# A change to a kernel

A Trainium2 kernel in raw Bass. Each change is traced through the code before it is run; then its result is given, and at the end why.

## The inputs

The reference program's inputs, by name, type and shape:

~~~text
L0_attn_x: float32 [4, 512, 128]
L0_attn_W_in: float32 [128, 512]
L0_attn_conv_w: float32 [256, 1, 4]
L0_attn_conv_b: float32 [256]
L0_attn_W_x: float32 [256, 40]
L0_attn_W_dt: float32 [8, 256]
L0_attn_b_dt: float32 [256]
L0_attn_A_log: float32 [256, 16]
L0_attn_D: float32 [256]
L0_attn_W_out: float32 [256, 128]
L0_ffn_gate_w: float32 [128, 32]
L0_ffn_gate_bias: float32 [32]
L0_ffn_shared_gate_w: float32 [128, 256]
L0_ffn_shared_down_w: float32 [128, 128]
L0_ffn_expert_gate_w: float32 [32, 128, 128]
L0_ffn_expert_down_w: float32 [32, 64, 128]
L1_attn_wq: float32 [128, 128]
L1_attn_wk: float32 [128, 128]
L1_attn_wv: float32 [128, 128]
L1_attn_wo: float32 [128, 128]
L1_attn_Aq: float32 [128, 8]
L1_attn_Bq: float32 [8, 128]
L1_attn_Av: float32 [128, 8]
L1_attn_Bv: float32 [8, 128]
L1_ffn_w_gate: int32 [384, 128]
L1_ffn_w_up: int32 [384, 128]
L1_ffn_w_down: int32 [128, 384]
~~~

## The kernel

This version passes the check below. Parts that the changes do not touch are left out, as marked.

~~~python
from contextlib import ExitStack
import numpy as np
import concourse.bass as bass
from concourse import mybir
F32 = mybir.dt.float32
BF16 = mybir.dt.bfloat16
I32 = mybir.dt.int32
U32 = mybir.dt.uint32
ALU = mybir.AluOpType
ACT = mybir.ActivationFunctionType
AX_X = mybir.AxisListType.X
P = 128
BATCH, SEQ = 4, 512
TILES = BATCH * SEQ // P
TPB = SEQ // P
HALVES = 2
STATES = 16
TAPS = 4
PAD = TAPS - 1
DT_RANK = 8
BC = 2 * STATES
PARTS = 3
EXPERTS, TOPK, EH = 32, 4, 64
PAIRS = EXPERTS // 2
SHARED = PAIRS
EPS = 1e-5
# ... lines 27 to 32 stand in the diff
HIDDEN, HID_CHUNKS = 384, 3
LORA_R, LORA_SCALE = 8, 32.0 / 8.0
QUANT = 1.0 / 127.0
N_STORES = 6
QUADS = 4
PERIODS = 16
W_SLOTS, REP_SLOTS = 4, 3
SCALE = float(DH) ** -0.5
# ... lines 41 to 47 stand in the diff
    COMB = 4
    stats = sb("stats", [P, TILES, 6])
    mean_var = sb("mean_var", [P, TILES, 2])
# ... lines 51 to 70 left out
    LOW = BC
# ... lines 72 to 78 left out
    early_du = sb("du", [P, BATCH - 1, HALVES, SEQ])
    early_delta = sb("delta", [P, BATCH - 1, HALVES, SEQ])
    delta = [early_delta[:, b] for b in range(BATCH - 1)] + [T["last_delta"][:]]
    du = [early_du[:, b] for b in range(BATCH - 1)] + [T["last_du"][:]]
    zpos = du
    xtm, xnP, A = T["xtm"], T["xnP"], T["A"]
    u, sres, low = T["u"], T["sres"], T["low"]
    x_in = [sem(f"x_in{g}") for g in range(BATCH)]
    ident_in, small_in, win_in, proj_in = sem("ident_in"), sem("small_in"), sem("win_in"), sem("proj_in")
    eps_set, pads_set, a_ready, a_neg, tap_ready = (sem(n) for n in ("eps_set", "pads_set", "a_ready", "a_neg", "tap_ready"))
# ... lines 89 to 92 left out
    xi_ready, res_ready, u_ready, sres_ready, low_kept, low_ready, z_ready = (sem(n) for n in (
        "xi_ready", "res_ready", "u_ready", "sres_ready", "low_kept", "low_ready", "z_ready"))
    conv_step, conv_ready, conv0_ready, u0_ready = (sem(n) for n in ("conv_step", "conv_ready", "conv0_ready",
                                                                     "u0_ready"))
    abs_done, expz_done, softlog_ready, zpos_done, delta_ready, skip_ready = (
        sem(n) for n in ("abs_done", "expz_done", "softlog_ready", "zpos_done", "delta_ready", "skip_ready"))
    du_ready = sem("du_ready")
    c_out, comb_out, delta_out, du_out = T["c_out"], T["comb_out"], T["delta_out"], T["du_out"]
# ... lines 101 to 105 left out
    n_small, n_proj = len(small), len(proj)
    block = ctx.enter_context(nc.Block())
    @block.sync
    def _(sp):
# ... lines 110 to 112 left out
        sp.dma_start(T["ident"][:], D["ident"]).then_inc(ident_in, 16)
        load_x(1)
        sp.dma_start(W_in[:], D["W_in"]).then_inc(win_in, 16)
        sp.dma_start(taps[:], D["taps"]).then_inc(win_in, 16)
        load_x(2)
        load_x(3)
        for dst, name in proj:
            sp.dma_start(dst, D[name]).then_inc(proj_in, 16)
        for dst, src in T["expert_loads"]:
            sp.dma_start(dst, src).then_inc(T["experts_in"], 16)
        def store_c(b):
            sp.wait_ge(low_kept, b + 1)
            sp.dma_start(T["c_dram"][b], low[STATES:BC, b, :]).then_inc(c_out[min(b, 1)], 16)
        def store_scan(b):
            sp.wait_ge(delta_ready, b + 1)
            sp.dma_start(T["delta_dram"][b].rearrange("k p t -> p k t"), delta[b]).then_inc(delta_out[b], 16)
            sp.wait_ge(du_ready, b + 1)
            sp.dma_start(T["du_dram"][b].rearrange("k p t -> p k t"), du[b]).then_inc(du_out[b], 16)
        for dst, src in T["w1_loads"]:
            sp.dma_start(dst, src).then_inc(T["w1_in"], 16)
        store_c(0)
        sp.wait_ge(c_out[0], 16)
# ... lines 135 to 156 stand in the diff
            sp.wait_ge(delta_out[b], 16)
            sp.wait_ge(du_out[b], 16)
    @block.gpsimd
    def _(pool):
        nc.gpsimd.memset(eps[:], EPS).then_inc(eps_set, 1)
        nc.gpsimd.memset(xnP[:, :, 0:PAD], 0.0).then_inc(pads_set, 1)
        for dst, name in small:
            pool.dma_start(dst[:], D[name]).then_inc(small_in, 16)
        pool.wait_ge(proj_in, 16 * n_proj)
        pool.wait_ge(ident_in, 16)
        for k in range(HALVES):
            nc.gpsimd.tensor_tensor(T["skip_diag"][:, k, :], T["ident"][:], skip[:, k:k + 1].to_broadcast([P, P]),
                                    ALU.mult).then_inc(skip_ready, 1)
        pool.wait_ge(skip_ready, HALVES)
    @block.scalar
    def _(act):
# ... lines 173 to 181 left out
        def gates(b):
            act.wait_ge(conv0_ready, b + 1)
            nc.scalar.activation(u[:, b, 0, :], bank[:, XI, :], ACT.Silu, bias=conv_b[:, 0:1]).then_inc(u0_ready, 1)
            act.wait_ge(res_ready, b + 1)
            nc.scalar.activation(sres[:, b], bank[:, RES:RES + 2, :], ACT.Silu).then_inc(sres_ready, 1)
            act.wait_ge(conv_ready, b + 1)
            nc.scalar.activation(u[:, b, 1, :], conv[:], ACT.Silu, bias=conv_b[:, 1:2]).then_inc(u_ready, 1)
        def low_rank(b):
            act.wait_ge(low_ready, b + 1)
            nc.scalar.copy(low[:, b, :], bank[0:LOW + DT_RANK, BCB, :]).then_inc(low_kept, 1)
        def absolute(b):
            act.wait_ge(z_ready, b + 1)
            for k in range(HALVES):
                ins = nc.scalar.activation(delta[b][:, k, :], bank[:, Z + k, :], ACT.Abs, bias=b_dt[:, k:k + 1])
            ins.then_inc(abs_done, 1)
        def exponential(b):
            act.wait_ge(abs_done, b + 1)
            nc.scalar.activation(delta[b], delta[b], ACT.Exp, scale=-1.0).then_inc(expz_done, 1)
        def logarithm(b):
            act.wait_ge(expz_done, b + 1)
            nc.scalar.activation(delta[b], delta[b], ACT.Ln, bias=1.0).then_inc(softlog_ready, 1)
# ... lines 203 to 210 left out
        act.wait_ge(proj_in, 16 * n_proj)
        gates(0)
        act.wait_ge(logits_ready, 1)
# ... lines 214 to 238 stand in the diff
        def statistics(b):
            dve.wait_ge(x_in[b], 16)
            for n in range(b * TPB, (b + 1) * TPB):
# ... lines 242 to 245 left out
        def normalise(b):
# ... lines 247 to 250 left out
            for n in range(b * TPB, (b + 1) * TPB):
                last = nc.vector.tensor_scalar(xn[:, n, :], xtm[:, n, :], mean_var[:, n, 0:1], rstd[:, n:n + 1],
                                               ALU.subtract, ALU.mult)
            last.then_inc(xn_ready, 1)
# ... lines 255 to 264 left out
        def convolve(b):
            dve.wait_ge(xi_ready, b + 1)
            if not isinstance(b, int) or b > 0:
                dve.wait_ge(u_ready, b)
            xi = bank[:, XI + 1, :]
            nc.vector.tensor_scalar(conv[:], xi, tap_columns[:, TAPS - 1:TAPS], None, ALU.mult).then_inc(conv_step, 1)
            for back in range(1, TAPS):
                dve.wait_ge(conv_step, b * (TAPS - 1) + back)
                tap = TAPS - 1 - back
                nc.vector.scalar_tensor_tensor(
                    out=conv[:, back:], in0=xi[:, 0:SEQ - back], scalar=tap_columns[:, tap:tap + 1],
                    in1=conv[:, back:], op0=ALU.mult, op1=ALU.add
                ).then_inc(conv_step if back < TAPS - 1 else conv_ready, 1)
        def positive(b):
            dve.wait_ge(abs_done, b + 1)
            for k in range(HALVES):
                ins = nc.vector.tensor_scalar(zpos[b][:, k, :], bank[:, Z + k, :], b_dt[:, k:k + 1], 0.0,
                                              ALU.add, ALU.max)
            ins.then_inc(zpos_done, 1)
        dve.wait_ge(proj_in, 16 * n_proj)
        convolve(0)
        dve.wait_ge(small_in, 16 * n_small)
        dve.wait_ge(scores_ready, 1)
        bias = gate_bias[:].unsqueeze(1).to_broadcast([P, TILES, EXPERTS])
        nc.vector.tensor_tensor(biased[:], scores[:], bias, ALU.add).then_inc(route, 1)
# ... lines 290 to 299 left out
        iota_b = iota[:].unsqueeze(1).to_broadcast([P, TILES, EXPERTS])
        step = 2
        for k in range(TOPK):
            chosen = top_f[:, :, k:k + 1].to_broadcast([P, TILES, EXPERTS])
# ... lines 304 to 306 left out
            if k > 0:
                nc.vector.tensor_tensor(hit[:, 0], hit[:, 0], hit[:, 1], ALU.add).then_inc(route, 1)
                step += 1
# ... lines 310 to 315 stand in the diff
        dve.wait_ge(route, step + 2)
        nc.vector.reciprocal(winv[:], wsum[:]).then_inc(route, 1)
        dve.wait_ge(route, step + 3)
        by_batch = lambda t: t.rearrange("p (b n) e -> p b n e", n=TPB)
# ... lines 320 to 343 stand in the diff
        def turn(b):
            pe.wait_ge(xn_ready, b + 1)
            for n in range(TPB):
                last = nc.tensor.transpose(bank[:, TURN + b, n * P:(n + 1) * P], xn[:, b * TPB + n, :], T["ident"][:])
            last.then_inc(turned, 1)
        def in_proj(b, first):
            if not first:
                pe.wait_ge(conv_ready, b)
            nc.tensor.matmul(bank[:, XI + 1, :], W_in[:, P:2 * P], xnP[:, b, PAD:], start=True, stop=True
# ... lines 353 to 355 left out
            for tap in range(TAPS):
                mm = nc.tensor.matmul(bank[:, XI, :], W_tap[:, tap, :], xnP[:, b, tap:tap + SEQ],
                                      start=(tap == 0), stop=(tap == TAPS - 1))
            mm.then_inc(conv0_ready, 1)
            if not first:
                pe.wait_ge(sres_ready, b)
            for k in range(HALVES):
                mm = nc.tensor.matmul(bank[:, RES + k, :], W_in[:, (2 + k) * P:(3 + k) * P], xnP[:, b, PAD:],
                                      start=True, stop=True)
            mm.then_inc(res_ready, 1)
        def b_and_c(b, first):
# ... lines 367 to 369 left out
            for k in range(HALVES):
                mm = nc.tensor.matmul(bank[0:LOW + DT_RANK, BCB, :], W_x[:, k, :], u[:, b, k, :],
                                      start=(k == 0), stop=(k == 1))
            mm.then_inc(low_ready, 1)
        def z(b):
# ... lines 375 to 377 left out
            for k in range(HALVES):
                mm = nc.tensor.matmul(bank[:, Z + k, :], W_dt[LOW:, k * P:(k + 1) * P], low[LOW:, b, :],
# ... lines 380 to 392 left out
        for n in range(TILES):
            cols = slice(PAD + (n % TPB) * P, PAD + (n % TPB + 1) * P)
            last = nc.tensor.matmul(logits[:, n * EXPERTS:(n + 1) * EXPERTS], xnP[:, n // TPB, cols], gate_w[:],
# ... lines 396 to 406 left out
        for n in range(TPB):
            last = nc.tensor.transpose(bank[:, COMB, n * P:(n + 1) * P], comb[:, n, :, :].rearrange("p b e -> p (b e)"), T["ident"][:])
        last.then_inc(comb_turned, 1)
# ... lines 410 to 412 left out
def load_c(sp, T, b, q):
    src = T["c_dram"][b, 4 * q:4 * q + 4, :].unsqueeze(0).to_broadcast([32, 4, SEQ])
    sp.dma_start(T["c_rep"][:, q, :], src).then_inc(T["c_in"][q], 16)
def load_weights(sp, T, n):
    e = n // PERIODS * EXPERTS + n % PERIODS * 2
    src = T["comb_dram"][e:e + 2, :].unsqueeze(0).to_broadcast([EH, 2, SEQ])
    sp.dma_start(T["w_rep"][:, n % W_SLOTS, :], src).then_inc(T["w_in"][n % W_SLOTS], 16)
def rep_of(n):
    return n // 8 * 2 + n % 2
def load_rows(sp, T, r, name):
    b, half, gp, slot = r // 4, r // 2 % 2, r % 2, r % REP_SLOTS
    for g in range(2):
        rows = T[name + "_dram"][b, half, 64 * gp + 32 * g:64 * gp + 32 * g + 32, :]
        sp.dma_start(T[name + "_rep"][:, slot, g, :], rows.unsqueeze(1).to_broadcast([32, 4, SEQ])
                     ).then_inc(T[name + "_in"][slot], 16)
# ... lines 428 to 434 stand in the diff
    N, M = PERIODS, PERIODS + 1
    NN, NX = BATCH * PERIODS, BATCH * HALVES
    A_SLOTS, C_SLOTS, G_SLOTS = 6, 4, 5
    dA = sb("dA", [P, A_SLOTS, 2, SEQ])
    h = sb("h", [P, 2, 2, SEQ])
    hC = sb("hC", [P, C_SLOTS, 2, SEQ])
# ... lines 441 to 444 left out
    B_ready, g_ready, v_ready, down_done, sums_done = (sem(n) for n in (
        "B_ready", "g_ready", "v_ready", "down_done", "sums_done"))
# ... lines 447 to 452 stand in the diff
    def last_period(r):
        return r // 2 * 8 + 6 + r % 2
    @block.sync
    def _(sp):
        def next_delta(r):
            if REP_SLOTS <= r < 4 * BATCH:
                sp.wait_ge(dA_ready, last_period(r - REP_SLOTS) + 1)
                load_rows(sp, T, r, "delta")
        def next_du(r):
            if REP_SLOTS <= r < 4 * BATCH:
                sp.wait_ge(dBu_done, last_period(r - REP_SLOTS) + 1)
# ... lines 464 to 466 left out
        for n in range(1, NN):
            if n == N:
                sp.wait_ge(T["delta_out"][BATCH - 1], 16)
                sp.wait_ge(T["du_out"][BATCH - 1], 16)
# ... lines 471 to 485 left out
    def _(pe):
# ... lines 487 to 512 left out
        def down(x):
# ... lines 514 to 516 left out
            if i < SHARED:
                pe.wait_ge(weighted_done, b * N + i + 1)
                src = weighted[:, i % 2, :]
            else:
                pe.wait_ge(hidden_done, x + 1)
                src = hidden_shared[:]
            w = T["down"][:, i, :] if i < SHARED else T["shared_down"][:]
            nc.tensor.matmul(bank[:, O_BANK, :], w, src, start=(i == 0), stop=(i == SHARED)).then_inc(down_done, 1)
        def sums(m):
            if m < 0:
                return
            x, q = m // QUADS, m % QUADS
            if q == 0:
                if x > 0:
# ... lines 531 to 537 stand in the diff
            mm.then_inc(sums_done, 1)
        spread_b(0)
# ... lines 540 to 543 left out
        for n in range(NN):
            b, i, x = n // N, n % N, unit(n)
            if n == NN - 1:
# ... lines 547 to 565 left out
                    down(x - 2)
            if n % 4 == 2:
# ... lines 568 to 577 stand in the diff
            if n >= NN:
                return
            r = rep_of(n)
            act.wait_ge(T["delta_in"][r % REP_SLOTS], 32 * (r // REP_SLOTS + 1))
            if n >= A_SLOTS:
                act.wait_ge(scan_done, n - A_SLOTS + 1)
            for g in range(2):
                scale = A[:, n // 8 % 2, n % 8 // 2, 2 * (n % 2) + g:2 * (n % 2) + g + 1]
                ins = nc.scalar.activation(dA[:, n % A_SLOTS, g, g:], delta_rep[:, r % REP_SLOTS, g, g:], ACT.Exp,
                                           scale=scale)
            ins.then_inc(dA_ready, 1)
        def silu(x):
# ... lines 590 to 594 left out
            nc.scalar.activation(silu_g[:, x % G_SLOTS, :], bank[:, G_BANK + x % 2, :], ACT.Silu).then_inc(silu_ready, 1)
        def keep_y(x):
            act.wait_ge(sums_done, QUADS * (x + 1))
            nc.scalar.copy(u[:, x // 2, x % 2, :], bank[:, SUM, :]).then_inc(y_kept, 1)
        def keep_out(b):
            act.wait_ge(down_done, M * (b + 1))
            nc.scalar.copy(xnP[:, b, PAD:], bank[:, O_BANK, :]).then_inc(out_kept, 1)
# ... lines 602 to 605 left out
        for n in range(NN):
# ... lines 607 to 620 left out
                    silu(x + 5)
            if n % 8 == 1 and n > 1:
# ... lines 623 to 629 stand in the diff
    def _(dve):
        def expert_hidden(x):
            b, i = x // M, x % M
            dve.wait_ge(v_ready, x + 1)
            dve.wait_ge(silu_ready, x + 1)
# ... lines 635 to 642 left out
            nc.vector.tensor_tensor(dst, silu_g[:, x % G_SLOTS, :], bank[:, V_BANK, :], ALU.mult).then_inc(hidden_done, 1)
# ... lines 644 to 646 left out
        for n in range(NN):
# ... lines 648 to 650 left out
            if n > 0:
                dve.wait_ge(scan_done, n)
            spread = bank[:, B_BANK, :].unsqueeze(1).to_broadcast([P, 2, SEQ])
            nc.vector.tensor_tensor(bank[:, DBU:DBU + 2, :], du_rep[:, r % REP_SLOTS], spread, ALU.mult
                                    ).then_inc(dBu_done, 1)
            if i == 0 and n > 0:
                expert_hidden(x - 1)
            if n == NN - 1:
                expert_hidden(x)
            dve.wait_ge(dBu_done, n + 1)
            dve.wait_ge(dA_ready, n + 1)
            if n >= 2:
                dve.wait_ge(hC_done, n - 1)
# ... lines 664 to 669 stand in the diff
            pool.wait_ge(y_kept, x + 1)
            y = u[:, x // 2, x % 2, :]
# ... lines 672 to 683 stand in the diff
                pool.wait_ge(down_done, unit(n - 2) + 1)
            nc.gpsimd.tensor_tensor(weighted[:, i % 2, :], hidden[:, i % 2, :], w_rep[:, n % W_SLOTS, :],
# ... lines 686 to 693 stand in the diff
        src = T[name][b].rearrange("h r c t -> h (r c) t")
        src = src[GH * g:GH * (g + 1)].rearrange("h r t -> r h t")
        sp.dma_start(rows[QK0:QK1, g, :, :], src).then_inc(T["stack_in"][g], 16)
# ... lines 697 to 705 stand in the diff
    C, NX = HID_CHUNKS, BATCH * HID_CHUNKS
    NQ = TPB
    PCOLS = sum(SEQ - j * P for j in range(NQ))
    first = [sum(SEQ - i * P for i in range(j)) for j in range(NQ + 1)]
    G, NT = GROUPS, BATCH * GROUPS
    v_all = sb("v_all", [P, TILES, P])
    v_aug = sb("v_aug", [P, 2, TPB, GH, 32])
    q_rows, k_rows, q_free = T["q_rows"], T["k_rows"], T["q_free"]
    qk_parts = sb("qk_parts", [P, 2, 2, PARTS, SEQ], BF16)
    mixed = sb("mixed", [P, 2, SEQ])
    w_int = sb("w_int", [P, 3, HIDDEN], I32)
    w_ffn = sb("w_ffn", [P, 3, HIDDEN])
# ... lines 718 to 733 left out
    negmax = sb("negmax", [P, NQ, GH])
    negrest = sb("negrest", [P, NQ, GH])
    neg_parts = sb("neg_parts", [P, 2, NQ, PARTS, GH], BF16)
    neg_t = sb("neg_t", [PARTS * GH, 2, SEQ], BF16)
    probs = sb("probs", [P, 2, GH, PCOLS])
    avT = sb("avT", [P, SEQ])
    inv_sum = sb("inv_sum", [P, NQ, GH])
    att = sb("att", [P, NQ, P])
    attT = sb("attT", [P, SEQ])
    result = sb("result", [P, NQ, P])
# ... lines 744 to 751 stand in the diff
        "hg_ready", "hv_ready", "silu1_ready", "hid_done", "down_ready", "x2_done"))
    rot_ready, rope_done, v_ready, v_kept, turn_step = (sem(n) for n in (
        "rot_ready", "rope_done", "v1_ready", "v_kept", "turn_step"))
    parts_ready = [sem(f"parts_ready{k}") for k in range(2)]
    parts_out = [sem(f"parts_out{b}") for b in range(BATCH)]
    stack_in = T["stack_in"]
    m_in = [sem(f"m_in{k}") for k in range(2)]
    s1_ready, max_done, neg_step, neg_ready, m_turned, neg_t_ready = (sem(n) for n in (
        "s1_ready", "max_done", "neg_step", "neg_ready", "m_turned", "neg_t_ready"))
    v_set, s2a_ready, s2b_ready, p_a, p_b, av_done, avT_ready, av_turned, inv_done, att_done = (sem(n) for n in (
        "v_set", "s2a_ready", "s2b_ready", "p_a", "p_b", "av_done", "avT_ready", "av_turned", "inv_done", "att_done"))
    att_turned, attT_ready, o_ready, result_ready, result_out = (sem(n) for n in (
        "att_turned", "attT_ready", "o_ready", "result_ready", "result_out"))
    chunks = ([(0, (0, 1, 2, 3)), (1, (0, 1)), (1, (2, 3))] + [(i, (hl,)) for i in (2, 3) for hl in range(GH)])
    NCH = len(chunks)
    EARLY = 2 * NCH
    out_dram = out.rearrange("b (n p) c -> b p n c", p=P)
    block = ctx.enter_context(nc.Block())
    def s1_bank(n):
        return S1 + (n % 2 if n < EARLY else (n - EARLY) % S1_BANKS)
    def s1_before(n):
        for k in range(n - 1, -1, -1):
            if s1_bank(k) == s1_bank(n):
# ... lines 775 to 786 stand in the diff
    def _(sp):
        sp.dma_start(cos[:], D["cos"]).then_inc(table_in, 16)
        sp.dma_start(sin[:], D["sin"]).then_inc(table_in, 16)
        sp.dma_start(w_int[:], D["w_ffn"]).then_inc(wint_in, 16)
        sp.dma_start(w_o[:], D["wo"]).then_inc(wo_in, 16)
        def store_parts(b):
# ... lines 793 to 797 left out
            for c, part, n in ((0, 0, 3), (3, 1, 2), (5, 2, 1)):
                dst = T["k_stack"][b, :, :, c:c + n, :].rearrange("h r c t -> (h r) c t")
                src = qk_parts[:, b % 2, 1, part:part + 1, :].to_broadcast([P, n, SEQ])
                sp.dma_start(dst, src).then_inc(parts_out[b], 16)
        def place_max(t):
            sp.wait_ge(neg_t_ready, t + 1)
            for rows in (q_rows, q_free):
                sp.dma_start(rows[QK1:QK2, t % G, :, :], neg_t[:, t % 2, :]).then_inc(m_in[t % 2], 16)
        def store(b):
            sp.wait_ge(result_ready, b + 1)
# ... lines 808 to 815 stand in the diff
            load_stack(sp, T, t)
        store_parts(1)
# ... lines 818 to 820 left out
        for s in range(NT + 2):
            t = s + 3
            if G <= t < NT:
                if t % G == 0:
                    sp.wait_ge(parts_out[t // G], 16 * N_STORES)
                sp.wait_ge(s2b_ready, s * GH)
# ... lines 827 to 833 left out
    def _(pool):
# ... lines 835 to 839 left out
        def split(b, k):
            x, rest = rot_c[:, k, :], rot_s[:, k, :]
            hi, mid, low = (qk_parts[:, b % 2, k, m, :] for m in range(PARTS))
# ... lines 843 to 855 left out
        def split_max(t):
# ... lines 857 to 863 left out
            hi, mid, low = (neg_parts[:, t % 2, :, j, :] for j in range(PARTS))
# ... lines 865 to 891 left out
        pool.wait_ge(v_set, NT)
    @block.tensor
# ... lines 894 to 902 stand in the diff
                pe.wait_ge(x1_ready, b)
            for n in range(TPB):
                mm = nc.tensor.transpose(bank[:, MIXED, n * P:(n + 1) * P], mixed[:, b % 2, n * P:(n + 1) * P],
                                         ident[:])
            mm.then_inc(mixed_turned, 1)
        def turn_xn(b):
# ... lines 909 to 913 left out
            for n in range(TPB):
                mm = nc.tensor.transpose(bank[:, XN[b % 2], n * P:(n + 1) * P], u[:, b, 0, n * P:(n + 1) * P], ident[:])
            mm.then_inc(turned, 1)
        def rotated(b, k):
            if b >= BATCH:
                return
# ... lines 920 to 926 stand in the diff
                mm = nc.tensor.matmul(bank[:, ROT_BANK + j, :], w[:], xnT[:, b, :], start=True, stop=True)
            mm.then_inc(rot_ready, 1)
        def gate(x):
            if x >= NX:
# ... lines 931 to 935 left out
            else:
                pe.wait_ge(silu_ready, x)
            nc.tensor.matmul(bank[:, HG_BANK, :], w_ffn[:, 0, m * P:(m + 1) * P], xnT[:, b, :],
# ... lines 939 to 947 stand in the diff
        def value(b):
            if b == 0:
                pe.wait_ge(mixed_ready, BATCH)
            else:
                pe.wait_ge(x2_done, b)
            for n in range(TPB):
                mm = nc.tensor.matmul(bank[:, VAL_BANK, n * P:(n + 1) * P], xnT[:, b, n * P:(n + 1) * P], w_v[:],
                                      start=True, stop=True)
            mm.then_inc(v_ready, 1)
        def down(b):
            pe.wait_ge(hid_done, (b + 1) * C)
            pe.wait_ge(v_kept, b + 1)
            for n in range(TPB):
                for m in range(C):
                    mm = nc.tensor.matmul(bank[:, X_BANK, n * P:(n + 1) * P], hid[:, m, n * P:(n + 1) * P],
                                          w_ffn[:, 2, m * P:(m + 1) * P], start=(m == 0), stop=(m == C - 1))
            mm.then_inc(down_ready, 1)
        def max_chunk(t, n):
            if t >= NT:
                return
            if n == 0:
                pe.wait_ge(stack_in[t % G], 48 * (t // G + 1))
# ... lines 970 to 982 left out
            for s, hl in enumerate(heads):
                for rows, lo, hi in ((q_free, 0, i * P), (q_rows, i * P, width)):
                    if lo < hi:
                        mm = nc.tensor.matmul(dst[:, s * width + lo:s * width + hi],
# ... lines 987 to 989 left out
        def early(b, k):
            for n in early_chunks(b, k):
                max_chunk(n // NCH, n % NCH)
        def turn_max(t):
# ... lines 994 to 1002 left out
            if t > G and t % G == 2:
                pe.wait_ge(attT_ready, t // G)
            for i in range(NQ):
                src = neg_parts[:, t % 2, i].rearrange("p j h -> p (j h)")
                mm = nc.tensor.matmul(bank[0:PARTS * GH, M_BANK, i * P:(i + 1) * P], src, identb[:],
                                      start=True, stop=True)
            mm.then_inc(m_turned, 1)
        def scores(t, hl, half):
            if t >= NT:
                return
            h = t * GH + hl
            if hl == 0 and half == 0:
                pe.wait_ge(m_in[t % 2], 32 * (t // 2 + 1))
            if h > 0:
                pe.wait_ge((p_a, p_b)[half], h)
# ... lines 1018 to 1024 stand in the diff
                    if lo < hi:
                        mm = nc.tensor.matmul(bank[:, S2 + min(j, 2), at + lo - j * P:at + hi - j * P],
                                              k_rows[0:QK2, t % G, hl, j * P:(j + 1) * P],
                                              rows[0:QK2, t % G, hl, lo:hi], start=True, stop=True)
            mm.then_inc((s2a_ready, s2b_ready)[half], 1)
        def values(t, tiles):
            if not 0 <= t < NT:
                return
            if tiles[0] == 0:
                pe.wait_ge(v_set, t + 1)
# ... lines 1035 to 1041 stand in the diff
                    mm = nc.tensor.matmul(bank[32 * hl:32 * hl + 32, AV_BANK, j * P:SEQ], v_aug[:, t % 2, j, hl, :],
                                          probs[:, t % 2, hl, first[j]:first[j + 1]],
                                          start=(j == 0), stop=(j == NQ - 1))
            if tiles[-1] == NQ - 1:
                mm.then_inc(av_done, 1)
        def turn_values(t):
# ... lines 1048 to 1053 left out
            if t >= G and t % G == 0:
                pe.wait_ge(result_ready, t // G)
            for n in range(NQ):
                mm = nc.tensor.transpose(bank[:, T_BANK, n * P:(n + 1) * P], avT[:, n * P:(n + 1) * P], ident[:])
            mm.then_inc(av_turned, 1)
        def turn_att(b):
            pe.wait_ge(att_done, b * G + G)
            pe.wait_ge(neg_t_ready, min((b + 1) * G + 2, NT))
            for n in range(NQ):
                mm = nc.tensor.transpose(bank[:, M_BANK, n * P:(n + 1) * P], att[:, n, :], ident[:])
            mm.then_inc(att_turned, 1)
        def project(b):
            pe.wait_ge(attT_ready, b + 1)
            pe.wait_ge(neg_t_ready, min((b + 1) * G + 3, NT))
            for n in range(NQ):
                mm = nc.tensor.matmul(bank[:, T_BANK, n * P:(n + 1) * P], attT[:, n * P:(n + 1) * P], w_o[:],
                                      start=True, stop=True)
            mm.then_inc(o_ready, 1)
        pe.wait_ge(T["w1_in"], 16 * T["n_w1"])
        for k in range(2):
# ... lines 1074 to 1085 stand in the diff
        up(0)
        turn_xn(1)
        turn_mixed(2)
# ... lines 1089 to 1095 left out
        turn_mixed(3)
        down(0)
        gate(3)
        up(3)
        rotated(1, 0)
        value(1)
# ... lines 1102 to 1114 stand in the diff
            rotated(b, 0)
            up(C * b)
            early(b, 0)
            gate(C * b + 1)
            early(b, 1)
# ... lines 1120 to 1122 left out
            early(b, 2)
# ... lines 1124 to 1254 left out
            keep_values(s - 1)
            exps(s, 3, 0)
            exps(s, 3, 1)
# ... lines 1258 to 1267 stand in the diff
            xs = xtm[:, b * TPB:(b + 1) * TPB, :]
            nc.vector.tensor_tensor(xs, xs, bank[:, MIXED, :].rearrange("p (n c) -> p n c", c=P),
                                    ALU.add).then_inc(x1_ready, 1)
            dve.wait_ge(x1_ready, b + 1)
# ... lines 1272 to 1286 left out
        def lora_weights():
            dve.wait_ge(lora_ready, 1)
            for w, k in ((w_q, 0), (w_v, 1)):
                nc.vector.scalar_tensor_tensor(out=w[:], in0=bank[:, LORA, k * P:(k + 1) * P], scalar=LORA_SCALE,
                                               in1=w[:], op0=ALU.mult, op1=ALU.add).then_inc(w_ready, 1)
            dve.wait_ge(w_ready, 2)
            for w, ws in ((w_q, w_qs), (w_k, w_ks)):
                nc.vector.tensor_copy(ws[:, 0::2], w[:, 1::2]).then_inc(w_ready, 1)
                nc.vector.tensor_copy(ws[:, 1::2], w[:, 0::2]).then_inc(w_ready, 1)
# ... lines 1296 to 1318 left out
        def reduce_chunk(t, n):
# ... lines 1320 to 1325 left out
            src = bank[:, s1_bank(done), 0:len(heads) * width].rearrange("p (h k) -> p h k", k=width)
            if n == 0 and t >= 2:
                dve.wait_ge(neg_step, 4 * (t - 2) + 1)
            nc.vector.reduce_max(rowmax[:, t % 2, i, heads[0]:heads[-1] + 1], src, AX_X).then_inc(max_done, 1)
        def early(b, k):
            for n in early_chunks(b, k):
                reduce_chunk(n // NCH, n % NCH)
        def normalise(t):
# ... lines 1334 to 1337 left out
            src = bank[:, T_BANK, :].rearrange("p (n h d) -> p n h d", n=NQ, h=GH)
            nc.vector.reciprocal(inv_sum[:], src[:, :, :, DH]).then_inc(inv_done, 1)
            dve.wait_ge(inv_done, t + 1)
            if g == 0 and t > 0:
                dve.wait_ge(att_turned, t // G)
            dst = att[:, :, g * GH * DH:(g + 1) * GH * DH].rearrange("p n (h d) -> p n h d", h=GH)
            nc.vector.tensor_tensor(dst, src[:, :, :, 0:DH], inv_sum[:].unsqueeze(3).to_broadcast([P, NQ, GH, DH]),
                                    ALU.mult).then_inc(att_done, 1)
        def finish(b):
            dve.wait_ge(o_ready, b + 1)
            if b > 0:
                dve.wait_ge(result_out, 16 * b)
# ... lines 1350 to 1358 stand in the diff
        statistics(1)
        mix_outputs(3)
# ... lines 1361 to 1369 left out
        add_ffn(0)
        normalise_input(3)
# ... lines 1372 to 1383 stand in the diff
            hidden(C * b)
            early(b, 0)
            early(b, 1)
            early(b, 2)
            rope(b, 1)
            hidden(C * b + 1)
            early(b, 3)
            early(b, 4)
            hidden(C * b + 2)
            early(b, 5)
# ... lines 1394 to 1396 left out
        for s in range(NT + 2):
# ... lines 1398 to 1403 left out
            if done is not None:
                finish(done)
            for n in range(8, NCH):
                reduce_chunk(s + 2, n)
# ... lines 1408 to 1414 stand in the diff
        tensors(ctx, {
            "xtm": ([P, TILES, P], F32), "ident": ([P, P], F32), "identb": ([P, P], BF16),
            "u": ([P, BATCH, HALVES, SEQ], F32), "xnP": ([P, BATCH, PAD + SEQ], F32),
            "w_out": ([P, HALVES, P], F32), "w_q": ([P, P], F32), "w_k": ([P, P], F32), "w_v": ([P, P], F32),
            "lora_a": ([LORA_R, 2, P], F32), "lora_b": ([LORA_R, 2, P], F32)})
        T["w1_loads"] = [(T["lora_a"][:, 0, :], D["Aq_t"]), (T["lora_a"][:, 1, :], D["Av_t"]),
                         (T["lora_b"][:, 0, :], D["Bq"]), (T["lora_b"][:, 1, :], D["Bv"]),
                         (T["w_q"][:], D["wq"]), (T["w_k"][:], D["wk"]), (T["w_v"][:], D["wv"])]
        T["n_w1"] = len(T["w1_loads"])
        T["w1_in"] = ctx.enter_context(nc.semaphore("w1_in"))
        T["experts_in"] = ctx.enter_context(nc.semaphore("experts_in"))
        with ExitStack() as layer0:
# ... lines 1427 to 1443 left out
            T["comb_out"] = layer0.enter_context(nc.semaphore("comb_out"))
# ... lines 1445 to 1456 left out
def kernel(**inputs):
# ... lines 1458 to 1462 left out
    I = {k: np.asarray(v) for k, v in inputs.items()}
# ... lines 1464 to 1475 left out
    theta = (np.arange(SEQ, dtype=np.float32)[:, None]
             / np.float32(10000.0) ** (np.arange(0, DH, 2, dtype=np.float32) / DH)[None, :])
    spread = lambda t: np.tile(np.repeat(t.T, 2, axis=0), (HEADS, 1))
    sign = np.tile(np.array([-1, 1], np.float32), P // 2)[:, None]
    row, at = np.arange(QK0)[:, None], (np.arange(SEQ) % P)[None, :]
    k_mask = np.where(at == 2 * row, 2.0 ** -48, np.where(at == 2 * row + 1, 2.0 ** 48, 0.0))
    q_mask = np.where(at < 2 * row, -2.0 ** 78, np.where(at == 2 * row, -2.0 ** -18, 0.0))
    ffn = np.stack([I["L1_ffn_w_gate"].T, I["L1_ffn_w_up"].T,
# ... lines 1484 to 1491 stand in the diff
        "taps": np.broadcast_to(I["L0_attn_conv_w"][0:P, 0, :].T[None], (P, TAPS, P)),
        "conv_b": halves(I["L0_attn_conv_b"]), "tap_columns": I["L0_attn_conv_w"][P:, 0, :],
        "W_x": np.concatenate([w_x[:, :, DT_RANK:], w_x[:, :, 0:DT_RANK]], axis=2), "W_dt": I["L0_attn_W_dt"],
        "b_dt": halves(I["L0_attn_b_dt"]), "a_log": packed(I["L0_attn_A_log"]), "D": halves(I["L0_attn_D"]),
        "W_out": halves(I["L0_attn_W_out"]), "gate_w": I["L0_ffn_gate_w"],
        "gate_bias": np.broadcast_to(I["L0_ffn_gate_bias"][None, :], (P, EXPERTS)),
# ... lines 1498 to 1500 left out
        "ident": ident, "identb": ident.astype(bf16), "sel_b": sel_b.reshape(STATES, QUADS, P), "sel_sum": sel_sum,
# ... lines 1502 to 1504 left out
    feed, D = {}, {}
    for name, a in arrays.items():
        a = np.ascontiguousarray(a)
        feed["in_" + name] = a
        D[name] = nc.dram_tensor("in_" + name, a.shape, mb.dt.from_np(a.dtype), kind="ExternalInput").ap()
# ... lines 1510 to 1513 left out
~~~

## The check

Each version is built for the chip and then run in the instruction-level simulator with its race detector on. The run must end, and the outputs must be finite and agree with the reference within bounds. A version can fail by a data race, a semaphore race, a deadlock, NaN or inf, wrong values, a read of memory that it has not written, or a refusal by the build. The simulator fills memory that was never written with NaN and refuses most reads of bytes that still belong to an earlier tile. The race detector takes semaphore waits and drains, with what follows from them, as order. Queue order serves between TensorE's matmuls and transposes, except in the row-tile case below; on another engine it does not order a compute instruction's write after an earlier compute instruction's read, whatever the distance. It also counts as data races, when nothing orders them, two engines on one PSUM bank and 32-partition quadrant, reads included; two matmuls from different row tiles of one tiling mode into one bank and quadrant; and two Pool instructions in which different Q7 cores both read or both write the same 16 partitions, the cores being counted from each operand's start partition. A wait on an engine's compute instruction covers its earlier compute instructions. Most reads of SBUF or PSUM bytes last written under another tensor's name are refused, padding included.

## Change 1, to the kernel above

~~~diff
--- before.py
+++ after.py
@@ -27,6 +27,7 @@
 HEADS, DH = 16, 8
 GROUPS, GH = 4, 4
 COMBOS = 6
+MAMBA = (3, 6, 4, 5)
 QK0 = 64
 QK1 = QK0 + COMBOS * DH
 QK2 = QK1 + PARTS
@@ -41,7 +42,7 @@
 def prepare(nc, D, T, ctx):
     sb = lambda n, s, d=F32: ctx.enter_context(nc.sbuf_tensor(n, s, d))
     sem = lambda n: ctx.enter_context(nc.semaphore(n))
-    bank = ctx.enter_context(nc.psum_tensor("bank0", [P, 8, 512], F32))
+    bank = T["bank"]
     XI, RES, BCB, Z = 0, 2, 5, 6
     TURN, LOGITS = 4, 5
     logits = bank[:, LOGITS, :]
@@ -135,22 +136,21 @@
         for q in range(QUADS):
             load_c(sp, T, 0, q)
         store_c(1)
+        store_scan(0)
+        sp.wait_ge(delta_out[0], 16)
+        sp.wait_ge(du_out[0], 16)
+        for r in range(2):
+            load_rows(sp, T, r, "delta")
+            load_rows(sp, T, r, "du")
         store_c(2)
         sp.wait_ge(comb_ready, 1)
         sp.dma_start(T["comb_dram"], combT[:]).then_inc(comb_out, 16)
         sp.wait_ge(comb_out, 16)
         for n in range(W_SLOTS):
             load_weights(sp, T, n)
-        store_scan(0)
-        sp.wait_ge(delta_out[0], 16)
-        sp.wait_ge(du_out[0], 16)
-        for r in range(2):
-            load_rows(sp, T, r, "delta")
-            load_rows(sp, T, r, "du")
-        for b in range(1, BATCH - 1):
+        store_c(BATCH - 1)
+        for b in range(1, BATCH):
             store_scan(b)
-        store_c(BATCH - 1)
-        store_scan(BATCH - 1)
         sp.wait_ge(T["experts_in"], 16 * len(T["expert_loads"]))
         sp.wait_ge(c_out[1], 16 * (BATCH - 1))
         for b in range(1, BATCH - 1):
@@ -214,25 +214,27 @@
         nc.scalar.activation(scores[:].rearrange("p a b -> p (a b)"), logits, ACT.Sigmoid).then_inc(scores_ready, 1)
         gates(1)
         low_rank(0)
-        for b in range(2, BATCH):
-            gates(b)
-            absolute(b - 2)
-            low_rank(b - 1)
-        L = BATCH - 1
+        gates(2)
+        absolute(0)
+        low_rank(1)
+        exponential(0)
+        act.wait_ge(small_in, 16 * n_small)
+        nc.scalar.activation(A[:], A[:], ACT.Exp).then_inc(a_ready, 1)
+        logarithm(0)
+        gates(3)
+        absolute(1)
+        low_rank(2)
         act.wait_ge(comb_turned, 1)
         nc.scalar.copy(combT[:], bank[:, COMB, :]).then_inc(comb_ready, 1)
-        for b in range(L - 1):
-            exponential(b)
-        absolute(L - 1)
-        exponential(L - 1)
-        low_rank(L)
-        act.wait_ge(small_in, 16 * n_small)
-        nc.scalar.activation(A[:], A[:], ACT.Exp).then_inc(a_ready, 1)
-        for b in range(L):
-            logarithm(b)
-        absolute(L)
-        exponential(L)
-        logarithm(L)
+        exponential(1)
+        absolute(2)
+        low_rank(3)
+        exponential(2)
+        logarithm(1)
+        logarithm(2)
+        absolute(3)
+        exponential(3)
+        logarithm(3)
         act.wait_ge(comb_ready, 1)
     @block.vector
     def _(dve):
@@ -310,6 +312,13 @@
                 dve.wait_ge(route, step)
         convolve(2)
         positive(0)
+        def finish(b):
+            dve.wait_ge(zpos_done, b + 1)
+            dve.wait_ge(softlog_ready, b + 1)
+            nc.vector.tensor_tensor(delta[b], zpos[b], delta[b], ALU.add).then_inc(delta_ready, 1)
+            dve.wait_ge(delta_ready, b + 1)
+            dve.wait_ge(u_ready, b + 1)
+            nc.vector.tensor_tensor(du[b], delta[b], u[:, b], ALU.mult).then_inc(du_ready, 1)
         nc.vector.tensor_tensor(scores[:], scores[:], hit[:, 0], ALU.mult).then_inc(route, 1)
         dve.wait_ge(route, step + 1)
         nc.vector.reduce_sum(wsum[:], scores[:], AX_X).then_inc(route, 1)
@@ -320,24 +329,16 @@
         nc.vector.tensor_tensor(comb[:].rearrange("p n b e -> p b n e"), by_batch(scores[:]),
                                 by_batch(winv[:].unsqueeze(2).to_broadcast([P, TILES, EXPERTS])),
                                 ALU.mult).then_inc(comb_done, 1)
-        for b in range(3, BATCH):
-            convolve(b)
-        def finish(b):
-            dve.wait_ge(softlog_ready, b + 1)
-            nc.vector.tensor_tensor(delta[b], zpos[b], delta[b], ALU.add).then_inc(delta_ready, 1)
-            dve.wait_ge(delta_ready, b + 1)
-            dve.wait_ge(u_ready, b + 1)
-            nc.vector.tensor_tensor(du[b], delta[b], u[:, b], ALU.mult).then_inc(du_ready, 1)
-        for b in range(1, BATCH - 1):
-            positive(b)
-        dve.wait_ge(zpos_done, BATCH - 1)
-        for b in range(BATCH - 1):
-            finish(b)
+        convolve(3)
+        finish(0)
+        positive(1)
         dve.wait_ge(a_ready, 1)
         nc.vector.tensor_scalar(A[:], A[:], -1.0, None, ALU.mult).then_inc(a_neg, 1)
-        positive(BATCH - 1)
-        dve.wait_ge(zpos_done, BATCH)
-        finish(BATCH - 1)
+        positive(2)
+        finish(1)
+        positive(3)
+        finish(2)
+        finish(3)
         dve.wait_ge(a_neg, 1)
     @block.tensor
     def _(pe):
@@ -428,7 +429,7 @@
 def mix(nc, T, ctx):
     sb = lambda n, s, d=F32: ctx.enter_context(nc.sbuf_tensor(n, s, d))
     sem = lambda n: ctx.enter_context(nc.semaphore(n))
-    bank = ctx.enter_context(nc.psum_tensor("bank1", [P, 8, 512], F32))
+    bank = T["bank"]
     DBU, SUM, B_BANK, V_BANK, O_BANK, G_BANK = 0, 2, 3, 4, 5, 6
     xnP, A, u, sres, low = T["xnP"], T["A"], T["u"], T["sres"], T["low"]
     delta_rep, du_rep, c_rep, w_rep = T["delta_rep"], T["du_rep"], T["c_rep"], T["w_rep"]
@@ -447,6 +448,7 @@
     dA_ready, silu_ready, out_kept, y_kept = (sem(n) for n in ("dA_ready", "silu_ready", "out_kept", "y_kept"))
     zero_set, dBu_done, scan_done, hidden_done = (sem(n) for n in ("zero_set", "dBu_done", "scan_done", "hidden_done"))
     hC_done, weighted_done, y_done = (sem(n) for n in ("hC_done", "weighted_done", "y_done"))
+    hC_last, y_last, mamba_done = (sem(n) for n in ("hC_last", "y_last", "mamba_done"))
     block = ctx.enter_context(nc.Block())
     def unit(n):
         return n // N * M + n % N
@@ -531,7 +533,7 @@
                     pe.wait_ge(y_kept, x)
                 nc.tensor.matmul(bank[:, SUM, :], T["skip_diag"][:, x % 2, :], u[:, x // 2, x % 2, :], start=True,
                                  stop=False)
-            pe.wait_ge(hC_done, 2 * m + 2)
+            pe.wait_ge(hC_done, min(2 * m + 2, NN - 1))
             for g in range(4):
                 mm = nc.tensor.matmul(bank[32 * g:32 * g + 32, SUM, :], T["sel_sum"][:],
                                       hC[:, (2 * m + g // 2) % C_SLOTS, g % 2, :], start=False, stop=(q == QUADS - 1))
@@ -568,10 +570,21 @@
                 gate(x + 4)
             if n < NN - 1:
                 value(x + 1)
+        def mamba(b):
+            pe.wait_ge(y_done, HALVES * (b + 1))
+            for k in range(HALVES):
+                nc.tensor.matmul(bank[:, MAMBA[b], :], T["w_out"][:, k, :], u[:, b, k, :], start=(k == 0), stop=(k == 1)
+                                 ).then_inc(mamba_done, 1)
         last = BATCH * M - 1
+        pe.wait_ge(dBu_done, NN)
+        mamba(0)
+        pe.wait_ge(hC_last, 1)
         sums(NN // 2 - 1)
         for x in range(last - 2, last + 1):
             down(x)
+        pe.wait_ge(silu_ready, last)
+        mamba(1)
+        pe.wait_ge(mamba_done, 2 * HALVES)
     @block.scalar
     def _(act):
         def decay(n):
@@ -623,7 +636,6 @@
                 keep_y(n // 8 - 1)
             if i == 1 and n > 1:
                 keep_out(n // N - 1)
-        keep_y(NX - 1)
         keep_out(BATCH - 1)
         act.wait_ge(out_kept, BATCH)
     @block.vector
@@ -664,6 +676,16 @@
             nc.vector.tensor_tensor_scan(row(h[:, n % 2]), row(dA[:, n % A_SLOTS]), row(bank[:, DBU:DBU + 2, :]), 0.0,
                                          ALU.mult, ALU.add).then_inc(scan_done, 1)
             expert_hidden(x + 1 if n == NN - 1 else x)
+        last = NN - 1
+        dve.wait_ge(scan_done, NN)
+        dve.wait_ge(T["c_in"][QUADS - 1], 16 * BATCH)
+        dve.wait_ge(sums_done, (last - C_SLOTS) // 2 + 1)
+        nc.vector.tensor_tensor(hC[:, last % C_SLOTS], h[:, last % 2],
+                                c_rep[:, QUADS - 1, :].unsqueeze(1).to_broadcast([P, 2, SEQ]), ALU.mult).then_inc(hC_last, 1)
+        dve.wait_ge(sums_done, QUADS * NX)
+        nc.vector.tensor_tensor(u[:, BATCH - 1, 1, :], bank[:, SUM, :], sres[:, BATCH - 1, 1, :], ALU.mult
+                                ).then_inc(y_last, 1)
+        dve.wait_ge(y_last, 1)
     @block.gpsimd
     def _(pool):
         def gated(x):
@@ -672,12 +694,13 @@
             nc.gpsimd.tensor_tensor(y, y, sres[:, x // 2, x % 2, :], ALU.mult).then_inc(y_done, 1)
         for n in range(NN):
             b, i, q, x = n // N, n % N, n % 8 // 2, unit(n)
-            pool.wait_ge(scan_done, n + 1)
-            pool.wait_ge(T["c_in"][q], 16 * (b + 1))
-            if n >= C_SLOTS:
-                pool.wait_ge(sums_done, (n - C_SLOTS) // 2 + 1)
-            nc.gpsimd.tensor_tensor(hC[:, n % C_SLOTS], h[:, n % 2],
-                                    c_rep[:, q, :].unsqueeze(1).to_broadcast([P, 2, SEQ]), ALU.mult).then_inc(hC_done, 1)
+            if n < NN - 1:
+                pool.wait_ge(scan_done, n + 1)
+                pool.wait_ge(T["c_in"][q], 16 * (b + 1))
+                if n >= C_SLOTS:
+                    pool.wait_ge(sums_done, (n - C_SLOTS) // 2 + 1)
+                nc.gpsimd.tensor_tensor(hC[:, n % C_SLOTS], h[:, n % 2],
+                                        c_rep[:, q, :].unsqueeze(1).to_broadcast([P, 2, SEQ]), ALU.mult).then_inc(hC_done, 1)
             pool.wait_ge(hidden_done, x + 1)
             pool.wait_ge(T["w_in"][n % W_SLOTS], 16 * (n // W_SLOTS + 1))
             if n >= 2:
@@ -686,8 +709,7 @@
                                     ALU.mult).then_inc(weighted_done, 1)
             if n % 8 == 2 and n > 2:
                 gated(n // 8 - 1)
-        gated(NX - 1)
-        pool.wait_ge(y_done, NX)
+        pool.wait_ge(y_done, NX - 1)
 def load_stack(sp, T, t):
     b, g = t // GROUPS, t % GROUPS
     for rows, name in ((T["q_rows"], "q_stack"), (T["k_rows"], "k_stack"), (T["q_free"], "q_stack")):
@@ -697,9 +719,9 @@
 def layer1(nc, D, T, out, ctx):
     sb = lambda n, s, d=F32: ctx.enter_context(nc.sbuf_tensor(n, s, d))
     sem = lambda n: ctx.enter_context(nc.semaphore(n))
-    bank = ctx.enter_context(nc.psum_tensor("bank2", [P, 8, 512], F32))
-    MAMBA, MIXED, XN, LORA = 3, 0, (1, 7), 7
-    HG_BANK, ROT_BANK, HV_BANK, X_BANK, VAL_BANK = 2, 3, 5, 6, 6
+    bank = T["bank"]
+    MIXED, XN, LORA = 0, (1, 7), 7
+    HG_BANK, ROT_BANK, HV_BANK, X_BANK, VAL_BANK = 2, 3, 6, 5, 5
     S1, S1_BANKS, S2, AV_BANK, M_BANK, T_BANK = 0, 3, 3, 6, 7, 7
     xtm, ident, identb, xnP, u = T["xtm"], T["ident"], T["identb"], T["xnP"], T["u"]
     w_q, w_k, w_v, lora_a, lora_b = T["w_q"], T["w_k"], T["w_v"], T["lora_a"], T["lora_b"]
@@ -744,8 +766,8 @@
     table_in, wint_in, rows_in, wo_in, eps_set, ones_set = (sem(n) for n in (
         "table_in", "wint_in", "rows_in", "wo_in", "eps1_set", "ones_set"))
     lora_ready, w_ready, w_cast = (sem(n) for n in ("lora_ready", "w_ready", "w_cast"))
-    mamba_ready, mixed_ready, mixed_turned, x1_ready = (sem(n) for n in (
-        "mamba_ready", "mixed_ready", "mixed_turned", "x1_ready"))
+    mamba_later, mixed_ready, mixed_turned, x1_ready = (sem(n) for n in (
+        "mamba_later", "mixed_ready", "mixed_turned", "x1_ready"))
     stat_done, aggr_done, std_done, rstd_done, xn_ready, turned, xnT_ready = (sem(n) for n in (
         "stat1_done", "aggr1_done", "std1_done", "rstd1_done", "xn1_ready", "turned1", "xnT1_ready"))
     hg_ready, hv_ready, silu_ready, hid_done, down_ready, x2_done = (sem(n) for n in (
@@ -775,12 +797,8 @@
                 return k
         return None
     def early_chunks(b, k):
-        if b == 1:
-            return [k - 4] if k >= 4 else []
-        if b == 0:
-            return []
-        n = 4 + 9 * (b - 2) + k
-        return [n] if k < 7 else [n, n + 1]
+        n = NCH * (b - 2) + (0, 2, 3, 4, 6, 7, 8, 9)[k]
+        return range(n, n + (2, 1, 1, 2, 1, 1, 1, 2)[k])
     def batch_of(t):
         return t // G if 0 <= t < NT and t % G == G - 1 else None
     @block.sync
@@ -808,8 +826,7 @@
             sp.dma_start(out_dram[b], result[:]).then_inc(result_out, 16)
         for rows, name, lo, hi in ((q_rows, "q_mask", 0, QK0), (k_rows, "k_mask", 0, QK0), (q_free, "no_mask", 0, QK0),
                                    (k_rows, "ones", QK1, QK2)):
-            src = D[name].unsqueeze(1).to_broadcast([hi - lo, G * GH, SEQ])
-            sp.dma_start(rows[lo:hi].rearrange("p g h t -> p (g h) t"), src).then_inc(rows_in, 16)
+            sp.dma_start(rows[lo:hi].rearrange("p g h t -> p (g h t)"), D[name]).then_inc(rows_in, 16)
         store_parts(0)
         sp.wait_ge(parts_out[0], 16 * N_STORES)
         for t in range(G):
@@ -894,9 +911,9 @@
     def _(pe):
         def mamba(b):
             for k in range(HALVES):
-                mm = nc.tensor.matmul(bank[:, MAMBA + b, :], T["w_out"][:, k, :], u[:, b, k, :],
+                mm = nc.tensor.matmul(bank[:, MAMBA[b], :], T["w_out"][:, k, :], u[:, b, k, :],
                                       start=(k == 0), stop=(k == 1))
-            mm.then_inc(mamba_ready, 1)
+            mm.then_inc(mamba_later, 1)
         def turn_mixed(b):
             pe.wait_ge(mixed_ready, b + 1)
             if b >= 1:
@@ -920,7 +937,7 @@
             pe.wait_ge(xnT_ready, b + 1)
             if b + k == 0:
                 pe.wait_ge(w_ready, 6)
-                pe.wait_ge(mixed_ready, 2)
+                pe.wait_ge(mixed_ready, 3)
             else:
                 pe.wait_ge(rope_done, 2 * (2 * b + k))
             for j, w in enumerate(((w_q, w_qs), (w_k, w_ks))[k]):
@@ -939,9 +956,7 @@
                              start=True, stop=True).then_inc(hg_ready, 1)
         def up(x):
             b, m = x // C, x % C
-            if x == 0:
-                pe.wait_ge(mixed_ready, 3)
-            else:
+            if x > 0:
                 pe.wait_ge(hid_done, x)
             nc.tensor.matmul(bank[:, HV_BANK, :], w_ffn[:, 1, m * P:(m + 1) * P], xnT[:, b, :],
                              start=True, stop=True).then_inc(hv_ready, 1)
@@ -1018,7 +1033,7 @@
             elif half == 0:
                 pe.wait_ge(rope_done, 4 * BATCH)
             else:
-                pe.wait_ge(hid_done, NX)
+                pe.wait_ge(x2_done, BATCH)
             for j in (2 * half, 2 * half + 1):
                 at = 2 * P if j == 3 else 0
                 for rows, lo, hi in ((q_rows, j * P, (j + 1) * P), (q_free, (j + 1) * P, SEQ)):
@@ -1035,7 +1050,7 @@
                 if t > 0:
                     pe.wait_ge(avT_ready, t)
                 else:
-                    pe.wait_ge(x2_done, BATCH)
+                    pe.wait_ge(hid_done, NX)
                 pe.wait_ge(p_b, (t + 1) * GH)
             for j in tiles:
                 for hl in range(GH):
@@ -1074,12 +1089,10 @@
             mm = nc.tensor.matmul(bank[:, LORA, k * P:(k + 1) * P], lora_a[:, k, :], lora_b[:, k, :],
                                   start=True, stop=True)
         mm.then_inc(lora_ready, 1)
-        mamba(0)
-        mamba(1)
         turn_mixed(0)
         mamba(2)
+        turn_mixed(1)
         mamba(3)
-        turn_mixed(1)
         turn_xn(0)
         rotated(0, 0)
         gate(0)
@@ -1102,13 +1115,9 @@
         gate(4)
         turn_xn(3)
         up(4)
-        early(1, 4)
         rotated(1, 1)
-        early(1, 5)
         gate(5)
-        early(1, 6)
         up(5)
-        early(1, 7)
         down(1)
         gate(6)
         for b in range(2, BATCH):
@@ -1258,10 +1267,10 @@
     @block.vector
     def _(dve):
         def mix_outputs(b):
-            dve.wait_ge(mamba_ready, b + 1)
             if b >= 2:
+                dve.wait_ge(mamba_later, b - 1)
                 dve.wait_ge(mixed_turned, b - 1)
-            nc.vector.tensor_tensor(mixed[:, b % 2, :], xnP[:, b, PAD:], bank[:, MAMBA + b, :],
+            nc.vector.tensor_tensor(mixed[:, b % 2, :], xnP[:, b, PAD:], bank[:, MAMBA[b], :],
                                     ALU.add).then_inc(mixed_ready, 1)
         def statistics(b):
             dve.wait_ge(mixed_turned, b + 1)
@@ -1350,9 +1359,9 @@
             nc.vector.tensor_tensor(result[:], xtm[:, b * TPB:(b + 1) * TPB, :],
                                     bank[:, T_BANK, :].rearrange("p (n c) -> p n c", c=P),
                                     ALU.add).then_inc(result_ready, 1)
-        lora_weights()
         mix_outputs(0)
         mix_outputs(1)
+        lora_weights()
         statistics(0)
         mix_outputs(2)
         normalise_input(0)
@@ -1372,12 +1381,8 @@
         hidden(3)
         rope(1, 0)
         hidden(4)
-        early(1, 4)
         rope(1, 1)
-        early(1, 5)
-        early(1, 6)
         hidden(5)
-        early(1, 7)
         add_ffn(1)
         for b in range(2, BATCH):
             rope(b, 0)
@@ -1408,7 +1413,7 @@
         dve.wait_ge(result_ready, BATCH)
 def program(nc, D, out):
     with ExitStack() as ctx:
-        T = {}
+        T = {"bank": ctx.enter_context(nc.psum_tensor("bank", [P, 8, 512], F32))}
         def tensors(stack, table):
             for name, (shape, dt) in table.items():
                 T[name] = stack.enter_context(nc.sbuf_tensor(name, shape, dt))
@@ -1484,8 +1489,8 @@
                     I["L1_ffn_w_down"].T.reshape(HID_CHUNKS, P, P).swapaxes(0, 1).reshape(P, HIDDEN)], axis=1)
     arrays = {
         "cos": spread(np.cos(theta)), "sin": spread(np.sin(theta)) * sign,
-        "q_mask": q_mask.astype(bf16), "k_mask": k_mask.astype(bf16), "no_mask": np.zeros((QK0, SEQ), bf16),
-        "ones": np.ones((PARTS, SEQ), bf16), "w_ffn": ffn,
+        "q_mask": np.tile(q_mask, (1, HEADS)).astype(bf16), "k_mask": np.tile(k_mask, (1, HEADS)).astype(bf16),
+        "no_mask": np.zeros((QK0, HEADS * SEQ), bf16), "ones": np.ones((PARTS, HEADS * SEQ), bf16), "w_ffn": ffn,
         "Aq_t": I["L1_attn_Aq"].T, "Av_t": I["L1_attn_Av"].T, "Bq": I["L1_attn_Bq"], "Bv": I["L1_attn_Bv"],
         "wq": I["L1_attn_wq"], "wk": I["L1_attn_wk"], "wv": I["L1_attn_wv"], "wo": I["L1_attn_wo"],
         "x": I["L0_attn_x"], "W_in": I["L0_attn_W_in"],
~~~

### Trace

1. Diff hunk by hunk.
- `MAMBA = (3, 6, 4, 5)` is global; one PSUM tensor `bank` replaces three.
- prepare SP: `store_scan(0)` and `load_rows` for r=0,1 move before `store_c(2)`.
- prepare ACT: the order of exponential/logarithm/absolute/low_rank, and A's Exp.
- prepare DVE: `finish` interleaved with `positive`.
- mix: `hC_last, y_last, mamba_done`; the last hC product and last gate move from Pool/ACT to DVE; `mamba(0)`, `mamba(1)` go to banks 3 and 6.
- layer1: HV 6, X/VAL 5; waits in rotated, up, scores, values; `early_chunks`; `mamba_later`; `lora_weights` moved.
- Mask DMAs read tables tiled on the host.

2. Single `bank`. A tensor of [P, 8, 512] F32 is 16 KiB per partition, all of PSUM. It is entered first in `T`, and the three old tensors are gone. mix_outputs(0) and (1) read banks 3 and 6 under the name that mix wrote, so no foreign-name read arises.

3. prepare ACT. Could a new order cycle with DVE or PE? The inserted `exponential(0)`, A's Exp and `logarithm(0)` wait on abs_done 1, small_in and expz_done 1: ACT's own results and a load. `gates(3)` needs `convolve(3)`, which needs u_ready 3 from `gates(2)`, earlier on ACT. DVE `finish(0)` needs softlog_ready 1, issued before `gates(3)`. No cycle here.

4. prepare, later trips. `absolute(2)` needs z(2), whose waits are left out; if those include zpos_done 2, `positive(1)` gives it after `finish(0)`. `positive(2)` needs abs_done 3. `finish(1)` needs log1, after `low_rank(3)`. `positive(3)` needs abs_done 4, after log2. `finish(2)` and `finish(3)` need log2 and log3. Each is reached with what stands before it. The removed `dve.wait_ge(zpos_done, ...)` lines reappear as `dve.wait_ge(zpos_done, b + 1)` inside finish; this orders the read of zpos[b] before du[b], the same bytes, is written after delta_ready.

5. A and the Z banks. A's Exp precedes a_ready, and DVE negates after `dve.wait_ge(a_ready, 1)`. Within one trip b, ACT and DVE both read banks 6 and 7, kept apart by `dve.wait_ge(abs_done, b + 1)`.

6. prepare SP. Does `store_scan(0)` before the comb store block someone? It waits delta_ready 1 and du_ready 1, which step 3 shows reachable without SP. `load_rows` follows the waits on delta_out[0] and du_out[0]. c_out[1] receives three stores and is awaited only at 48, so no partial count matters. delta_out[3] is awaited in mix at n == 16.

7. mix, last hC. NN=64, last=63. Pool now makes hC for n=0..62, so hC_done ends at 63. PE's `min(2 * m + 2, NN - 1)` gives 2 for m=0, 62 for m=30, 63 for m=31, then slot 3 by `pe.wait_ge(hC_last, 1)`. DVE writes slot 63%4=3 after scan_done 64, c_in[3]>=64 and sums_done>=(59)//2+1=30. That is sums(29), which read n=58,59, slot 3's last content. PE had waited hC_done 60 there, so Pool's write is ordered too.

8. Can hC_last cycle? PE waits for it after the loop. DVE needs spread 63, scan 63 and expert_hidden(67) first; their matmuls belong to the loop (some lines left out), and sums(29) precedes sums(31). Pool's n=62 and n=63 need scan_done 63, hidden_done 67 and earlier downs, not hC_last. The trailing downs 65..67 need weighted_done 63, 64, from Pool's n=62 and n=63, and hidden_done 68, issued before DVE waits sums_done 32. The cycle does not exist on the printed lines.

9. Last gate. keep_y runs at n=9..57, x=0..6; gated runs at n=10..58, x=0..6; y_done ends at 7, matching `NX - 1`. sums asks y_kept at most 7. DVE writes u[:,3,1] from bank 2 after `dve.wait_ge(sums_done, QUADS * NX)` = 32; the skip matmul reading the old u and keep_y(6) reading bank 2 both lie before that. One operand is PSUM and one SBUF: legal.

10. mix mamba. Bank 3 is B_BANK; `pe.wait_ge(dBu_done, NN)` ends its last DVE read. y_done 2 covers u[:,0]. Bank 6 is G_BANK + even x; silu_ready 67 covers x=0..66, and x=67 uses bank 7. y_done 4 covers u[:,1]. PE waits mamba_done 4 before the block ends. The w_out load line is left out; it is not among `w1_loads`, and prepare's SP awaits experts_in.

11. layer1 early banks. mamba(2) writes bank 4, mamba(3) bank 5. mix_outputs(2) waits mamba_later 1, mix_outputs(3) waits 2; (0) and (1) read results from the previous block. PE runs turn_mixed(0), mamba(2), turn_mixed(1), mamba(3); turn_mixed(1) needs x1_ready 1 from statistics(0), which follows mix 0, mix 1 and lora on DVE, none needing it. Reachable.

12. Bank handovers. rotated(0,0) writes bank 3, and bank 4 too, after mixed_ready 3: mixes 0 and 2 read. up(0) writes bank 6 with its wait removed; rotated(0,0) stands earlier on PE with mixed_ready 3, covering mix 1. value(0) takes bank 5 after mixed_ready 4. LORA bank 7 is read before w_ready 6, which PE awaits in rotated(0,0), ahead of turn_xn(1).

13. Late handovers. scores half 1 uses bank 5, now X/VAL, after x2_done 4; values uses bank 6, now HV, after hid_done 12. down follows v_kept, and value follows x2_done. The swapped waits match the swapped banks.

14. early_chunks. NCH = 3 + 8 = 11. For b=2: 0,1 / 2 / 3 / 4,5 / 6 / 7 / 8 / 9,10; for b=3 add 11, ending at 21 = EARLY - 1. None is missed. The waits of max_chunk are left out; with banks alternating, chunk n should need n-2 reduced. early(3)'s chunk 5 then needs 3, which DVE reaches before rope(b,1). early(4)'s chunk 6 needs 4, behind rope(b,1) and hidden(C*b+1) on DVE; PE's placement of rotated(b,1) and up(C*b+1) is left out. Not decided by printed lines, and nothing printed shows a cycle.

15. Masks. Destination 64 partitions by 4·4·512=8192 elements; source tiled HEADS=16 times 512 = 8192. `ones` is 3 by 8192. The values are unchanged and rows_in still gets four DMAs.

16. Weighing. No printed line fails. The riskiest new access is DVE's write to hC slot 3, closed by `dve.wait_ge(sums_done, (last - C_SLOTS) // 2 + 1)` and `pe.wait_ge(hC_last, 1)`. A deadlock around early(b, 4) is the remaining doubt. The forecast is a pass.

Verdict before the run: it passes the check (chance of passing: 82 in 100).

### Result

The version passed the check.

## Why change 1 passed

A near version read memory that it had not written, or went out of bounds:

~~~text
RuntimeError: Attempt to read data for psum tensor bank2 (id: 3) accessed memory that's potentially conflicting with
  - bank1 (line 432, 
~~~

From that version to this one:

~~~diff
--- before.py
+++ after.py
@@ -43,5 +43,5 @@
     sb = lambda n, s, d=F32: ctx.enter_context(nc.sbuf_tensor(n, s, d))
     sem = lambda n: ctx.enter_context(nc.semaphore(n))
-    bank = ctx.enter_context(nc.psum_tensor("bank0", [P, 8, 512], F32))
+    bank = T["bank"]
     XI, RES, BCB, Z = 0, 2, 5, 6
     TURN, LOGITS = 4, 5
@@ -430,5 +430,5 @@
     sb = lambda n, s, d=F32: ctx.enter_context(nc.sbuf_tensor(n, s, d))
     sem = lambda n: ctx.enter_context(nc.semaphore(n))
-    bank = ctx.enter_context(nc.psum_tensor("bank1", [P, 8, 512], F32))
+    bank = T["bank"]
     DBU, SUM, B_BANK, V_BANK, O_BANK, G_BANK = 0, 2, 3, 4, 5, 6
     xnP, A, u, sres, low = T["xnP"], T["A"], T["u"], T["sres"], T["low"]
@@ -720,5 +720,5 @@
     sb = lambda n, s, d=F32: ctx.enter_context(nc.sbuf_tensor(n, s, d))
     sem = lambda n: ctx.enter_context(nc.semaphore(n))
-    bank = ctx.enter_context(nc.psum_tensor("bank2", [P, 8, 512], F32))
+    bank = T["bank"]
     MIXED, XN, LORA = 0, (1, 7), 7
     HG_BANK, ROT_BANK, HV_BANK, X_BANK, VAL_BANK = 2, 3, 6, 5, 5
@@ -1414,5 +1414,5 @@
 def program(nc, D, out):
     with ExitStack() as ctx:
-        T = {}
+        T = {"bank": ctx.enter_context(nc.psum_tensor("bank", [P, 8, 512], F32))}
         def tensors(stack, table):
             for name, (shape, dt) in table.items():
~~~

The easiest place to break is the handover of `mamba(0)` and `mamba(1)` between blocks. They now run at the end of mix and write `bank[:, MAMBA[b], :]`, banks 3 and 6. Layer1 no longer computes them: its first `mix_outputs(0)` and `mix_outputs(1)` read those banks directly. The deciding rule is in the check as described: most reads of SBUF or PSUM bytes last written under another tensor's name are refused. `T = {"bank": ctx.enter_context(nc.psum_tensor("bank", [P, 8, 512], F32))}` keeps it, since both phases take `bank = T["bank"]`. `pe.wait_ge(mamba_done, 2 * HALVES)` makes PE wait for all four matmuls before its mix block ends.

The near version differs only in this: each phase enters its own tensor, so mix writes `bank1` and layer1 reads `bank2` over the same PSUM. Its message names exactly that pair, a read of `bank2` conflicting with `bank1`. The message does not print the instruction; likely it is `mix_outputs(0)`, the first printed layer1 read of a bank that mix, not layer1, wrote last. Before the change layer1 computed all four results itself under `bank2`, so no bank's contents crossed a name.

On a chip. No chip run of this version is shown, and a pass in the simulator leaves that open.

The trace in hindsight. The forecast was right. Step 2 decided it: one tensor replaces three, and the first two mix outputs read banks 3 and 6 under the name that mix wrote. The near version lacks exactly that, although step 16 ranked the hC slot 3 write as riskier. No step's conclusion proved false, but step 4 names the wrong wait if it is read as crediting `zpos_done` with holding back the write of `du[b]`: that wait orders the write of `zpos[b]` before its read, and `dve.wait_ge(delta_ready, b + 1)` orders the read before `du[b]` is written. Recounted: (63 - 4) // 2 + 1 = 30; `min(2 * m + 2, NN - 1)` gives 63 at m = 31; the early chunks end at 21, with `EARLY` 22. Steps 4, 8, 10 and 14 rested partly on left-out lines: the waits of `z`, the sums calls in the loop, the `w_out` load, and the placing of `rotated(b, 1)`. The result settles in the simulator the open doubt of step 14 about a deadlock around `early(b, 4)`.

To carry over. When a change moves a producer into an earlier phase and leaves its result in PSUM for the next, check that both phases reach those banks through one tensor declared outside both, because this checker refuses most reads under a second name.
